# A change to a kernel

A Trainium2 kernel in raw Bass. Each change is traced through the code before it is run; then its result is given, and at the end why.

## The inputs

The reference program's inputs, by name, type and shape:

~~~text
x: float32 [16, 128, 512]
ctx_512: float32 [16, 128, 128]
L0_xattn_q_norm_w: float32 [512]
L0_xattn_k_norm_w: float32 [128]
L0_xattn_w_out: float32 [512, 512]
L0_ffn_w_up_q: int32 [2048, 512]
L0_ffn_w_up_scale: float32 [2048, 8]
L0_ffn_b_up: float32 [2048]
L0_ffn_w_up_lora_a: float32 [512, 16]
L0_ffn_w_up_lora_b: float32 [16, 2048]
L0_ffn_w_down_q: int32 [512, 2048]
L0_ffn_w_down_scale: float32 [512, 32]
L0_ffn_b_down: float32 [512]
L0_ffn_w_down_lora_a: float32 [2048, 16]
L0_ffn_w_down_lora_b: float32 [16, 512]
~~~

## The kernel

This version passes the check below. Parts that the changes do not touch are left out, as marked.

~~~python
from contextlib import ExitStack
import concourse.bass as bass
import numpy as np
from concourse import mybir
F32 = mybir.dt.float32
F32R = mybir.dt.float32r
F16 = mybir.dt.float16
I32 = mybir.dt.int32
ALU = mybir.AluOpType
ACT = mybir.ActivationFunctionType
AXX = mybir.AxisListType.X
P = 128
EPS = 1e-5
SCALE_STEPS = 17
XN_SCALE = 1024.0
W_TOP, A_TOP, X2_TOP = 2.0 ** 13, 2.0 ** 10, 2.0 ** 14
BIG = 1e30
BPB = 4
SLOTS = 32
BASE = (0, 5, 11, 17)
R_STATS, R_CENTRE, R_ROPE = 0, 1, 2
R_KTURN, R_QTURN = 2, 3
R_SCORES = (4, 5, 6, 7)
R_EXP = (5, 6, 7, 8)
R_PROBS = (6, 7, 8, 9)
# ... lines 26 to 32 stand in the diff
    CK = ctx.shape[2]
    HD, NG = 32, 4
    NN = C // HD // NG
    H = wuq.shape[0]
    R = wua.shape[1]
    KC, HC = C // P, H // P
    NBLK = B // BPB
    QB = 64
    SC = float(np.float32(1.0) / np.sqrt(np.float32(HD)))
    assert T == P and CK == P and NBLK == 4 and HC == 16 and KC == 4 and NN == 4
    with ExitStack() as es:
        def sb(name, shape, dt=F32):
            return es.enter_context(nc.sbuf_tensor(name, shape, dt))
        def sem(name):
            return es.enter_context(nc.semaphore(name))
        wu_hi, wu_lo = sb("wu_hi", [P, KC, H], F16), sb("wu_lo", [P, KC, H], F16)
        wd_hi, wd_lo = sb("wd_hi", [P, HC, C], F16), sb("wd_lo", [P, HC, C], F16)
        wo_hi, wo_lo = sb("wo_hi", [P, NN, C], F32R), sb("wo_lo", [P, NN, C], F32R)
# ... lines 51 to 58 left out
        wo_raw = low_area[:, 0:2048].rearrange("p (j c) -> p j c", c=C)
        a_nat = low_area[:, 3072:3072 + (KC + HC) * R]
        a_parts = (low_area[:, 3392:3392 + (KC + HC) * R * 3 // 2].bitcast(F16)
# ... lines 62 to 64 left out
        qw_bc, kw_bc = high_area[:, 2368:2368 + C], high_area[:, 2880:2880 + CK]
        relu = sb("relu", [P, 2, BPB * P])
        R3 = 3 * R
        b_up_in, b_dn_in = high_area[0:R3, 0:H], sb("b_dn_in", [R3, C])
        b_up3 = low_area[0:R3, 2048:3072].bitcast(F16)
        a_dn3 = relu[0:R3].rearrange("p a b -> p (a b)").bitcast(F16)
        a_up3, b_dn3 = sb("a_up3", [R3, C], F16), sb("b_dn3", [R3, C], F16)
# ... lines 72 to 75 left out
        cw, sw = sb("cw", [P, C]), sb("sw", [P, C])
        cwk, swk = sb("cwk", [P, CK]), sb("swk", [P, CK])
        tabs = sb("tabs", [P, 2 * P + 2 * HD])
        ident, mask = tabs[:, 0:P], tabs[:, P:2 * P]
        cos_s, sin_s = tabs[:, 2 * P:2 * P + HD], tabs[:, 2 * P + HD:]
# ... lines 81 to 90 left out
        b_nat = sb("b_nat", [HC, P])
# ... lines 92 to 102 left out
        s_up, s_dn = sb("s_up", [P, HC, C // QB]), sb("s_dn", [P, KC, H // QB])
        b_up = sb("b_up", [P, HC])
        tops, tops_all = sb("tops", [P, 8]), sb("tops_all", [P, 8])
        tmp = sb("tmp", [P, 16])
        kap = sb("kap", [P, 8])
        su, sd = sb("su", [P, 1]), sb("sd", [P, 1])
        def bank(name):
            return es.enter_context(nc.psum_tensor(name, [P, 512], F32))
        ff = [bank("ff0"), bank("ff1")]
        sbk = [bank("sb0"), bank("sb1")]
        tb = [bank("tb0"), bank("tb1")]
        pvb = bank("pvb")
        prb = bank("prb")
        norm_w_in = sem("norm_w_in")
        consts_in, scales_in, wout_in = sem("consts_in"), sem("scales_in"), sem("wout_in")
# ... lines 118 to 122 left out
        y_free = [sem(f"y_free{i}") for i in range(BPB)]
        tops_zero, tops_ready, tops_reduced = sem("tops_zero"), sem("tops_ready"), sem("tops_reduced")
        scale_steps, scales_ready = sem("scale_steps"), sem("scales_ready")
        tables_ready, pool_consts, diag_zero = sem("tables_ready"), sem("pool_consts"), sem("diag_zero")
        bias_scaled = sem("bias_scaled")
        a_high, a_low, b_high, b_low = sem("a_high"), sem("a_low"), sem("b_high"), sem("b_low")
        ident_cast, b_turned = sem("ident_cast"), sem("b_turned")
        a_turned, a_copied = sem("a_turned"), sem("a_copied")
        wo_ordered = sem("wo_ordered")
        wo_turned, wo_high, wo_low = sem("wo_turned"), sem("wo_high"), sem("wo_low")
# ... lines 133 to 152 left out
        wo_nat = y
        def after(eng, s, value):
            if not isinstance(value, int) or value > 0:
                eng.wait_ge(s, value)
        def halves(v, swap):
            v = v.rearrange("p (h s d) -> p h s d", s=2, d=HD // 2)
            return v[:, :, ::-1, :] if swap else v
        def scale_of(t):
            g, j = divmod(t, 4)
            v = s_up[:, t, :] if g < 4 else s_dn[:, j, 8 * (g - 4):8 * (g - 4) + 8]
            return v.unsqueeze(2).broadcast_to([P, 8, QB])
# ... lines 164 to 169 stand in the diff
        def _(sp):
            def load_batch(A, c):
                after(sp, x1_ready, 4 * A - 3 + c)
                sp.dma_start(xt[:, c, :], x[4 * A + c]).then_inc(x_in[c], 16)
                after(sp, heads_out, 4 * A - 3 + c)
                sp.dma_start(kvt[:, c, :], ctx[4 * A + c]).then_inc(kv_in[c], 16)
            def load_group(g):
                if g >= 4:
# ... lines 178 to 196 stand in the diff
            load_batch(0, 3)
            for g in range(4, 8):
                load_group(g)
            with sp.Fori(0, NBLK - 1) as i:
                for c in range(BPB):
                    load_batch(i + 1, c)
        @block.gpsimd
        def _(pool):
            pool.dma_start(b_up_flat, wub.rearrange("r (a c) -> (r a) c", a=P // R)).then_inc(b_flat_in, 16)
# ... lines 206 to 220 stand in the diff
                pool.wait_ge(wq_in[g % 4], 16 * (g // 4 + 1))
                pool.tensor_scalar(v, vi, -7.5, 1.0, ALU.add, ALU.mult).then_inc(deq_g1, 1)
                pool.wait_ge(deq_g1, t // 2 + 1)
# ... lines 224 to 230 stand in the diff
                    p = c % 2
                    if r in R_PROBS:
                        m = r - R_PROBS[0]
                        pool.wait_ge(inv_sums, 4 * (n - 1) + m + 1)
# ... lines 235 to 240 stand in the diff
                    p = c % 2
                    if r == R_STATS:
                        pool.wait_ge(kv_in[c], 16 * A + 16)
                        kv = kvt[:, c, :]
                        after(pool, k_turned, n - 1)
                        pool.tensor_tensor(k_cos[:], kv, cwk[:], ALU.mult).then_inc(k_parts, 1)
                        pool.tensor_tensor(halves(k_sin[:], False), halves(kv, True), halves(swk[:], False),
                                           ALU.mult).then_inc(k_parts, 1)
                        pool.wait_ge(k_parts, 2 * n)
                        pool.tensor_tensor(k_sum[:], k_cos[:], k_sin[:], ALU.add).then_inc(k_summed, 1)
                        pool.wait_ge(norm_args, 2 * n)
                        pool.tensor_tensor(inv[:, p, :], arg[:, p, :], minus_half[:], ALU.pow).then_inc(norms, 1)
                        pool.wait_ge(norms, n)
                        pool.wait_ge(k_summed, n)
                        pool.tensor_tensor(k[:], k_sum[:], inv[:, p, 1:2].broadcast_to([P, CK]), ALU.mult).then_inc(k_ready, 1)
                    if r == R_CENTRE:
                        pool.wait_ge(x_centred, n)
                        pool.tensor_tensor(t_cos[:], xc[:], cw[:], ALU.mult).then_inc(q_cos, 1)
                    if r == R_PROJ:
                        pool.wait_ge(arg2_ready, n)
                        pool.tensor_tensor(inv2[:, p:p + 1], arg2[:, p:p + 1], minus_half[:, 0:1],
                                           ALU.pow).then_inc(norm2, 1)
            def residual(F, c):
# ... lines 264 to 284 stand in the diff
        @block.scalar
        def _(act):
            act.dma_start(tabs[:], tabs_d).then_inc(consts_in, 16)
            act.dma_start(a_nat[:, 0:KC * R].rearrange("p (c r) -> p c r", r=R),
                          wua.rearrange("(c p) r -> p c r", p=P)).then_inc(scales_in, 16)
            act.dma_start(a_nat[:, KC * R:].rearrange("p (c r) -> p c r", r=R),
                          wda.rearrange("(c p) r -> p c r", p=P)).then_inc(scales_in, 16)
            act.dma_start(b_nat[:], bu.rearrange("(c p) -> c p", p=P)).then_inc(scales_in, 16)
            def order_wout():
                act.wait_ge(wout_in, 16)
                for j in range(KC):
                    act.activation(wo_nat[:, j, :].rearrange("p (n g d) -> p n g d", g=NG, d=HD),
                                   wo_raw[:, j, :].rearrange("p (g n d) -> p n g d", g=NG, d=HD),
# ... lines 298 to 313 stand in the diff
                    act.wait_ge(a_turned, i + 1)
                    act.activation(dst, ff[i % 2][0:R3, :].bitcast(F16)[:, 0:n], ACT.Copy).then_inc(a_copied, 1)
            def weights(s):
                act.wait_ge(w_turned, s + 1)
                dst = wu_hi[:, s % 4, 512 * (s // 4):512 * (s // 4) + 512] if s < 16 else wd_hi[:, s - 16, :]
                act.activation(dst, ff[s % 2][:], ACT.Copy).then_inc(w_high, 1)
            def attention(A, s):
                for c in range(BPB):
                    r = s - BASE[c]
                    n = 4 * A + c + 1
                    p = c % 2
                    if r == R_STATS:
                        act.wait_ge(kv_in[c], 16 * A + 16)
                        act.activation(sq_junk[:], kvt[:, c, :], ACT.Square, accum_out=ssq[:, p:p + 1]).then_inc(ctx_sq, 1)
                    if r == R_KTURN:
                        act.wait_ge(k_turned, n)
                        if isinstance(A, int) and c == 0:
                            act.wait_ge(diag_zero, 2)
                        for g in range(NG):
                            d = slice(HD * g, HD * g + HD)
                            last = act.activation(kD_hi[d, g, :], pvb[d, 0:P], ACT.Copy)
                        last.then_inc(k_high, 1)
                    if r == R_QTURN:
                        act.wait_ge(q_turned, n)
                        act.activation(qT_hi[:].rearrange("p n t -> p (n t)"), prb[:], ACT.Copy).then_inc(q_high, 1)
                    if r in R_PT:
                        m = r - R_PT[0]
                        act.wait_ge(probs_turned, 4 * (n - 1) + m + 1)
                        act.activation(prT[:, :, m, :], tb[m % 2][:].rearrange("p (g t) -> p g t", g=NG),
                                       ACT.Copy).then_inc(probsT, 1)
                    if r == R_PV:
                        act.wait_ge(heads_out, n)
                        act.activation(oT_hi[:].rearrange("p n t -> p (n t)"), pvb[:], ACT.Copy).then_inc(o_high, 1)
                    if s == TURN2[c]:
                        act.wait_ge(xn2_turned, n)
                        act.activation(xnT_hi[:, :, P * c:P * c + P], prb[:].rearrange("p (k t) -> p k t", k=KC),
                                       ACT.Copy, scale=XN_SCALE).then_inc(xn_high, 1)
                for c in range(BPB):
                    r = s - BASE[c]
                    n = 4 * A + c + 1
                    p = c % 2
                    if r in R_EXP:
                        m = r - R_EXP[0]
                        act.wait_ge(row_max, 4 * (n - 1) + m + 1)
                        for g in range(NG):
                            j = 4 * m + g
                            last = act.activation(pr[:, m, g, :], pr[:, m, g, :], ACT.Exp,
                                                  bias=nmax[:, p, j:j + 1], scale=-1.0,
                                                  accum_out=rsum[:, p, j:j + 1])
                        last.then_inc(exps, 1)
            def hidden(F, h):
# ... lines 365 to 367 left out
                act.activation(relu[:, h % 2, :], ff[h % 2][:], ACT.Relu, bias=b_up[:, h:h + 1],
                               scale=su[:]).then_inc(relu_done, 1)
                act.wait_ge(relu_done, 16 * F + h + 1)
                act.activation(x2_hi[:, h, :], relu[:, h % 2, :], ACT.Copy).then_inc(x2_high, 1)
            def store(F, t):
                act.wait_ge(down_read, 4 * F + 4 + t + 1)
                act.dma_start(out_v[4 * F + t], y[:, t, :]).then_inc(y_free[t], 16)
            def feed_forward(F, s):
                if 1 <= s <= 16:
                    hidden(F, s - 1)
# ... lines 378 to 383 stand in the diff
                    attention(0, s)
# ... lines 385 to 397 stand in the diff
                    feed_forward(i, s)
                    attention(i + 1, s)
                store(i, 3)
            for s in range(SLOTS):
                feed_forward(NBLK - 1, s)
            store(NBLK - 1, 3)
            for t in range(BPB):
                act.wait_ge(y_free[t], 16 * NBLK + 16)
        @block.tensor
        def _(pe):
            def turn(dst, src, **kw):
                return pe.matmul(dst, src, ident[0:src.shape[0], 0:src.shape[0]], is_transpose=True, **kw)
            def wout_turn(m):
                if m == 0:
                    pe.wait_ge(consts_in, 16)
                    pe.wait_ge(wo_ordered, KC)
# ... lines 414 to 429 stand in the diff
                                            a_parts[:, b].rearrange("p k r -> p (k r)"), ident16[:])
                    last.then_inc(a_turned, 1)
            def weights(s):
                if s < 2:
                    pe.wait_ge(a_copied, 3)
                elif s < 30:
                    pe.wait_ge(w_low, s - 1)
# ... lines 437 to 452 stand in the diff
                for t in range(4):
                    last = turn(ff[s % 2][:, P * t:P * t + P], stage[:, g % 4, t, P * j:P * j + P],
                                start=False, stop=(t == 3), skip_group_check=True)
                last.then_inc(w_turned, 1)
            def attention(A, s):
                for c in range(BPB):
                    r = s - BASE[c]
                    n = 4 * A + c + 1
                    if r == R_KTURN:
                        pe.wait_ge(k_ready, n)
                        if isinstance(A, int) and c == 0:
                            pe.wait_ge(consts_in, 16)
                        after(pe, o_low, 4 * A + before(PV_AT, s))
                        turn(pvb[:, 0:P], k[:], start=True, stop=True).then_inc(k_turned, 1)
                    if r == R_QTURN:
                        pe.wait_ge(q_ready, n)
                        after(pe, x1_ready, 4 * A + before(PROJ_AT, s))
                        after(pe, xn_low, 4 * A + before(TURN2, s))
                        for m in range(NN):
                            last = turn(prb[:, P * m:P * m + P], q[:, P * m:P * m + P], start=True, stop=True)
                        last.then_inc(q_turned, 1)
                    if r in R_SCORES:
                        m = r - R_SCORES[0]
# ... lines 476 to 481 stand in the diff
                            last = pe.matmul(sbk[m % 2][:], a[:, m, :], b[:].rearrange("p g t -> p (g t)"),
                                             start=(i == 0), stop=(i == 2))
                        last.then_inc(scores, 1)
# ... lines 485 to 492 stand in the diff
                        last.then_inc(probs_turned, 1)
                    if r == R_PV:
                        pe.wait_ge(probsT, 4 * n)
                        after(pe, o_low, n - 1)
                        for g in range(NG):
                            d = slice(HD * g, HD * g + HD)
                            last = pe.matmul(pvb[d, :], kvt[:, c, d], prT[:, g].rearrange("p n t -> p (n t)"),
                                             start=True, stop=True)
                        last.then_inc(heads_out, 1)
                    if r == R_PROJ:
                        pe.wait_ge(o_low, n)
                        after(pe, x1_ready, n - 1)
                        after(pe, xn_low, 4 * A + before(TURN2, s))
                        if isinstance(A, int) and c == 0:
                            pe.wait_ge(wo_low, NN)
                        terms = ((oT_hi, wo_hi), (oT_lo, wo_hi), (oT_hi, wo_lo))
                        for i, (a, b) in enumerate(terms):
                            for m in range(NN):
                                last = pe.matmul(prb[:], a[:, m, :], b[:, m, :],
                                                 start=(i == 0 and m == 0), stop=(i == 2 and m == NN - 1))
                        last.then_inc(projected, 1)
                    if s == TURN2[c]:
# ... lines 515 to 517 left out
                        for m in range(KC):
                            last = turn(prb[:, P * m:P * m + P], xn2[:, c % 2, P * m:P * m + P], start=True, stop=True)
                        last.then_inc(xn2_turned, 1)
            def feed_forward(F, s):
                if s < HC:
# ... lines 523 to 529 left out
                    for m in range(KC):
                        for i, (a, b) in enumerate(terms):
                            last = pe.matmul(ff[s % 2][:], a[:, m, P * s:P * s + P], b[:, m, :],
                                             start=(m == 0 and i == 0), stop=(m == KC - 1 and i == 2))
                    last.then_inc(up_done, 1)
                else:
                    t, part = divmod(s - HC, 4)
# ... lines 537 to 542 left out
                    for h in range(4 * part, 4 * part + 4):
                        if t == 0:
                            pe.wait_ge(x2_low, 16 * F + h + 1)
                        for i, (a, b) in enumerate(terms):
                            last = pe.matmul(ff[t % 2][:], a[:, h, P * t:P * t + P], b[:, h, :],
                                             start=(h == 0 and i == 0), stop=(h == HC - 1 and i == 2))
                    if part == 3:
                        last.then_inc(down_done, 1)
# ... lines 551 to 562 stand in the diff
            pe.wait_ge(w_low, 28)
            pe.wait_ge(down_read, 4)
            with pe.Fori(0, NBLK - 1) as i:
                for s in range(SLOTS):
                    attention(i + 1, s)
                    feed_forward(i, s)
            for s in range(SLOTS):
                feed_forward(NBLK - 1, s)
# ... lines 571 to 580 stand in the diff
                dve.wait_ge(scales_in, 16 * 5)
                dve.wait_ge(b_flat_in, 16 * 2)
                for j, v in enumerate((s_up[:].rearrange("p a b -> p (a b)"), s_dn[:].rearrange("p a b -> p (a b)"),
                                       a_nat[:, 0:KC * R], a_nat[:, KC * R:], b_up_flat, b_dn_flat, b_nat[:])):
                    dve.tensor_reduce(tops[0:v.shape[0], j:j + 1], v, AXX, ALU.max,
                                      apply_absolute_value=True).then_inc(tops_ready, 1)
# ... lines 587 to 629 stand in the diff
                dve.wait_ge(wq_in[g % 4], 16 * (g // 4 + 1))
                dve.scalar_tensor_tensor(stage[:, g % 4, j, :].rearrange("p (b c) -> p b c", c=QB),
                                         stage_i[:, g % 4, j, :].rearrange("p (b c) -> p b c", c=QB), -7.5,
                                         scale_of(t), ALU.add, ALU.mult).then_inc(deq_v, 1)
            def weights(s):
                dve.wait_ge(w_high, s + 1)
                cols = slice(512 * (s // 4), 512 * (s // 4) + 512)
# ... lines 637 to 643 stand in the diff
                    p = c % 2
                    if r in R_PROBS:
# ... lines 646 to 651 stand in the diff
                    p = c % 2
                    if r == R_STATS:
                        dve.wait_ge(x_in[c], 16 * A + 16)
                        dve.bn_stats(stats[:, p, :], xt[:, c, :]).then_inc(x_stats, 1)
                    if r == R_CENTRE:
                        dve.wait_ge(norms, n)
                        after(dve, q_cos, n - 1)
# ... lines 659 to 664 stand in the diff
                        dve.wait_ge(q_cos, n)
                        dve.wait_ge(q_sin, n)
                        after(dve, q_turned, n - 1)
                        dve.tensor_tensor(q[:].rearrange("p (n g d) -> p g n d", g=NG, d=HD),
# ... lines 669 to 674 stand in the diff
                        dve.scalar_tensor_tensor(pr[:, m], sbk[m % 2][:].rearrange("p (g t) -> p g t", g=NG), -SC,
                                                 mask.unsqueeze(1).broadcast_to([P, NG, P]),
                                                 ALU.mult, ALU.add).then_inc(masked, 1)
                        dve.wait_ge(masked, 4 * (n - 1) + m + 1)
                        dve.tensor_reduce(nmax[:, p, 4 * m:4 * m + 4], pr[:, m], AXX, ALU.min).then_inc(row_max, 1)
            def attention_late(A, s):
                for c in range(BPB):
                    r = s - BASE[c]
                    n = 4 * A + c + 1
                    p = c % 2
                    if r == R_STATS:
                        dve.wait_ge(ctx_sq, n)
                        dve.wait_ge(x_stats, n)
                        dve.tensor_scalar(arg[:, p, 1:2], ssq[:, p:p + 1], 1.0 / CK, EPS,
                                          ALU.mult, ALU.add).then_inc(norm_args, 1)
                        dve.bn_aggr(mv[:, p, :], stats[:, p, :]).then_inc(x_moments, 1)
                        dve.wait_ge(x_moments, n)
                        dve.tensor_scalar(arg[:, p, 0:1], mv[:, p, 1:2], 1.0 + EPS, EPS * EPS,
                                          ALU.mult, ALU.add).then_inc(norm_args, 1)
                    if r == R_KTURN:
# ... lines 695 to 697 left out
                        for g in range(NG):
                            d = slice(HD * g, HD * g + HD)
                            last = dve.tensor_tensor(kD_lo[d, g, :], pvb[d, 0:P], kD_hi[d, g, :].bitcast(F32),
# ... lines 701 to 712 left out
                    if r == R_PROJ:
# ... lines 714 to 722 left out
                        dve.tensor_scalar(arg2[:, p:p + 1], mv2[:, p, 1:2], EPS, None, ALU.add).then_inc(arg2_ready, 1)
                    if r == R_NORM2:
                        dve.wait_ge(norm2, n)
                        after(dve, xn2_turned, n - 2)
                        dve.tensor_scalar(xn2[:, p, :], x1[:, c, :], mv2[:, p, 0:1], inv2[:, p:p + 1],
                                          ALU.subtract, ALU.mult).then_inc(xn2_ready, 1)
                    if s == TURN2[c]:
                        dve.wait_ge(xn_high, n)
                        dve.scalar_tensor_tensor(xnT_lo[:, :, P * c:P * c + P], prb[:].rearrange("p (k t) -> p k t", k=KC),
                                                 XN_SCALE, xnT_hi[:, :, P * c:P * c + P],
                                                 ALU.mult, ALU.subtract).then_inc(xn_low, 1)
            def result(F, t):
                dve.wait_ge(down_done, 4 * F + t + 1)
                dve.wait_ge(y_base, 4 * F + t + 1)
                dve.scalar_tensor_tensor(y[:, t, :], ff[t % 2][:], sd[:], y[:, t, :],
                                         ALU.mult, ALU.add).then_inc(down_read, 1)
            def x2_lows(F, s):
                if 1 <= s <= 16:
# ... lines 741 to 767 stand in the diff
                result(i, 3)
            for s in range(SLOTS):
# ... lines 770 to 776 left out
def shape_tables(T=128, HD=32, theta=10000.0):
    f = np.float32
    inv_freq = f(1.0) / np.power(f(theta), np.arange(0, HD, 2, dtype=f) / f(HD)).astype(f)
# ... lines 780 to 799 left out
~~~

## The check

Each version is built for the chip and then run in the instruction-level simulator with its race detector on. The run must end, and the outputs must be finite and agree with the reference within bounds. A version can fail by a data race, a semaphore race, a deadlock, NaN or inf, wrong values, a read of memory that it has not written, or a refusal by the build. The simulator fills memory that was never written with NaN and refuses most reads of bytes that still belong to an earlier tile. The race detector takes semaphore waits and drains, with what follows from them, as order. Queue order serves between TensorE's matmuls and transposes, except in the row-tile case below; on another engine it does not order a compute instruction's write after an earlier compute instruction's read, whatever the distance. It also counts as data races, when nothing orders them, two engines on one PSUM bank and 32-partition quadrant, reads included; two matmuls from different row tiles of one tiling mode into one bank and quadrant; and two Pool instructions in which different Q7 cores both read or both write the same 16 partitions, the cores being counted from each operand's start partition. A wait on an engine's compute instruction covers its earlier compute instructions. Most reads of SBUF or PSUM bytes last written under another tensor's name are refused, padding included.

## Change 1, to the kernel above

~~~diff
--- before.py
+++ after.py
@@ -26,7 +26,9 @@
 R_PT = (7, 8, 9, 10)
 R_PV, R_PROJ, R_NORM2 = 11, 12, 13
 TURN2 = (16, 19, 25, 31)
-LAG = 6
+DEQ_LEAD = 5
+WOUT_AT = 3
+LAG = 3
 def build(nc, x, ctx, qw, kw, wo, wuq, wus, bu, wua, wub, wdq, wds, bd, wda, wdb,
           tabs_d, out):
     B, T, C = x.shape
@@ -164,6 +166,11 @@
         block = es.enter_context(nc.Block())
         def before(slots, s, itself=False):
             return sum(v < s or (itself and v == s) for v in slots)
+        b_pieces = ((b_up3[:, 0:512], b_up_in[:, 0:512], 4), (b_up3[:, 512:], b_up_in[:, 512:], 4),
+                    (b_dn3[:], b_dn_in[:], 5))
+        def tiles_to_dequantise(s):
+            t = s - LAG + DEQ_LEAD
+            return range(DEQ_LEAD - LAG + 2) if s == 1 else range(t, t + 1) if 1 < s and t < SLOTS else ()
         PV_AT = tuple(v + R_PV for v in BASE)
         PROJ_AT = tuple(v + R_PROJ for v in BASE)
         @block.sync
@@ -178,19 +185,19 @@
                     after(sp, w_turned, 4 * (g - 3))
                 src = wuq_v[g] if g < 4 else wdq_v[g - 4]
                 sp.dma_start(stage_i[:, g % 4], src).then_inc(wq_in[g % 4], 16)
+            sp.dma_start(s_up[:], wus.rearrange("(c p) b -> p c b", p=P)).then_inc(scales_in, 16)
+            sp.dma_start(s_dn[:], wds.rearrange("(c p) b -> p c b", p=P)).then_inc(scales_in, 16)
             load_batch(0, 0)
-            for src, dst in ((qw, qw_bc), (kw, kw_bc)):
+            for src, dst in ((kw, kw_bc), (qw, qw_bc)):
                 n = src.shape[0]
                 sp.dma_start(dst, src.rearrange("(a n) -> a n", a=1).broadcast_to([P, n])).then_inc(norm_w_in, 16)
-            sp.dma_start(s_up[:], wus.rearrange("(c p) b -> p c b", p=P)).then_inc(scales_in, 16)
-            sp.dma_start(s_dn[:], wds.rearrange("(c p) b -> p c b", p=P)).then_inc(scales_in, 16)
-            sp.dma_start(wo_raw, wo.rearrange("(j p) c -> p j c", p=P)).then_inc(wout_in, 16)
+            load_group(0)
             load_batch(0, 1)
-            load_group(0)
             for i in range(3):
                 sp.dma_start(b_up_in[R * i:R * i + R], wub).then_inc(b_in, 16)
                 sp.dma_start(b_dn_in[R * i:R * i + R], wdb).then_inc(b_in, 16)
             load_group(1)
+            sp.dma_start(wo_raw, wo.rearrange("(j p) c -> p j c", p=P)).then_inc(wout_in, 16)
             load_batch(0, 2)
             load_group(2)
             load_group(3)
@@ -206,15 +213,12 @@
             pool.dma_start(b_dn_flat, wdb.rearrange("r (a c) -> (r a) c", a=P // R)).then_inc(b_flat_in, 16)
             pool.dma_start(bd_bc[:], bd.rearrange("(a n) -> a n", a=1).broadcast_to([P, C])).then_inc(down_bias_in, 16)
             pool.memset(minus_half[:], -0.5).then_inc(pool_consts, 1)
-            pool.wait_ge(norm_w_in, 16 * 2)
-            pool.wait_ge(consts_in, 16)
-            for dst, w, tab, swap in ((cwk, kw_bc, cos_s, False), (swk, kw_bc, sin_s, True),
-                                      (cw, qw_bc, cos_s, False), (sw, qw_bc, sin_s, True)):
-                n = w.shape[1] // HD
-                pool.tensor_tensor(halves(dst[:], False), halves(w, swap),
-                                   tab.rearrange("p (s d) -> p s d", s=2).unsqueeze(1).broadcast_to([P, n, 2, HD // 2]),
-                                   ALU.mult).then_inc(tables_ready, 1)
-            pool.wait_ge(tables_ready, 4)
+            def rotary_tables(*tables):
+                for dst, w, tab, swap in tables:
+                    n = w.shape[1] // HD
+                    pool.tensor_tensor(halves(dst[:], False), halves(w, swap),
+                                       tab.rearrange("p (s d) -> p s d", s=2).unsqueeze(1).broadcast_to([P, n, 2, HD // 2]),
+                                       ALU.mult).then_inc(tables_ready, 1)
             def dequant(t):
                 g, j = divmod(t, 4)
                 v, vi = stage[:, g % 4, j, :], stage_i[:, g % 4, j, :]
@@ -224,7 +228,7 @@
                 pool.wait_ge(scales_ready, 2)
                 pool.tensor_tensor(v.rearrange("p (b c) -> p b c", c=QB), v.rearrange("p (b c) -> p b c", c=QB),
                                    scale_of(t), ALU.mult).then_inc(deq_g, 1)
-            def attention(A, s):
+            def probabilities(A, s):
                 for c in range(BPB):
                     r = s - BASE[c]
                     n = 4 * A + c + 1
@@ -235,6 +239,7 @@
                         pool.tensor_tensor(pr[:, m], pr[:, m],
                                            rinv[:, p, 4 * m:4 * m + 4].unsqueeze(2).broadcast_to([P, NG, P]),
                                            ALU.mult).then_inc(probs, 1)
+            def attention(A, s):
                 for c in range(BPB):
                     r = s - BASE[c]
                     n = 4 * A + c + 1
@@ -264,21 +269,29 @@
                 pool.wait_ge(x1_ready, 4 * F + c + 1)
                 pool.wait_ge(y_free[c], 16 * F + 16)
                 pool.tensor_tensor(y[:, c, :], x1[:, c, :], bd_bc[:], ALU.add).then_inc(y_base, 1)
+            pool.wait_ge(norm_w_in, 16 * 2)
+            pool.wait_ge(consts_in, 16)
+            rotary_tables((cwk, kw_bc, cos_s, False), (swk, kw_bc, sin_s, True))
+            pool.wait_ge(tables_ready, 2)
             attention(0, 0)
+            pool.wait_ge(tops_ready, 7)
+            pool.partition_all_reduce(tops_all[:], tops[:], P, bass.bass_isa.ReduceOp.max).then_inc(tops_reduced, 1)
+            rotary_tables((cw, qw_bc, cos_s, False), (sw, qw_bc, sin_s, True))
             for t in (kD_hi, kD_lo):
                 pool.memset(t[:].bitcast(F32), 0.0).then_inc(diag_zero, 1)
-            pool.wait_ge(tops_ready, 7)
-            pool.partition_all_reduce(tops_all[:], tops[:], P, bass.bass_isa.ReduceOp.max).then_inc(tops_reduced, 1)
+            pool.wait_ge(tables_ready, 4)
             for s in range(1, SLOTS + LAG):
+                probabilities(0, s)
+                for t in tiles_to_dequantise(s):
+                    if t % 2:
+                        dequant(t)
                 attention(0, s)
-                t = s - LAG + 4
-                if 0 <= t < SLOTS and t % 2:
-                    dequant(t)
             pool.wait_ge(down_bias_in, 16)
             with pool.Fori(0, NBLK - 1) as i:
                 for s in range(SLOTS):
                     if s < BPB:
                         residual(i, s)
+                    probabilities(i + 1, s)
                     attention(i + 1, s)
             for c in range(BPB):
                 residual(NBLK - 1, c)
@@ -298,16 +311,17 @@
                                    ACT.Copy).then_inc(wo_ordered, 1)
             def wout_high(m):
                 act.wait_ge(wo_turned, m + 1)
-                act.activation(wo_hi[:, m, :], ff[m % 2][:], ACT.Copy).then_inc(wo_high, 1)
+                act.activation(wo_hi[:, m, :], tb[m % 2][:], ACT.Copy).then_inc(wo_high, 1)
             def lora_high():
                 act.wait_ge(scale_steps, SCALE_STEPS)
-                for i in (0, 2):
-                    for cols, chunks, kx in ((slice(0, KC * R), slice(0, KC), 2), (slice(KC * R, None), slice(KC, None), 3)):
-                        act.activation(a_parts[:, chunks, i, :], a_nat[:, cols].rearrange("p (c r) -> p c r", r=R),
-                                       ACT.Identity, scale=kap[:, kx:kx + 1]).then_inc(a_high, 1)
+                for cols, chunks, kx in ((slice(0, KC * R), slice(0, KC), 2), (slice(KC * R, None), slice(KC, None), 3)):
+                    src = a_nat[:, cols].rearrange("p (c r) -> p c r", r=R)
+                    act.activation(a_parts[:, chunks, 0:3:2, :],
+                                   src.unsqueeze(2).broadcast_to([P, src.shape[1], 2, R]),
+                                   ACT.Identity, scale=kap[:, kx:kx + 1]).then_inc(a_high, 1)
                 act.wait_ge(b_in, 16 * 6)
-                act.activation(b_up3, b_up_in, ACT.Identity, scale=kap[0:R3, 4:5]).then_inc(b_high, 1)
-                act.activation(b_dn3[:], b_dn_in[:], ACT.Identity, scale=kap[0:R3, 5:6]).then_inc(b_high, 1)
+                for dst, src, kx in b_pieces:
+                    act.activation(dst, src, ACT.Identity, scale=kap[0:R3, kx:kx + 1]).then_inc(b_high, 1)
             def lora_copy():
                 for i, dst in enumerate((a_up3[:], a_dn3[:, 0:1024], a_dn3[:, 1024:2048])):
                     n = 1024 if i else 512
@@ -378,6 +392,8 @@
                 if s in (20, 24, 28):
                     store(F, (s - 20) // 4)
             for s in range(SLOTS + LAG + 1):
+                if s == 2:
+                    lora_copy()
                 if s > LAG:
                     weights(s - LAG - 1)
                 if s < SLOTS:
@@ -385,13 +401,12 @@
                 if s == 0:
                     act.wait_ge(consts_in, 16)
                     act.activation(ident16[:], ident, ACT.Copy).then_inc(ident_cast, 1)
+                if s == 1:
+                    lora_high()
+                if s == 2:
                     order_wout()
-                if 1 <= s <= NN:
-                    wout_high(s - 1)
-                if s == LAG - 3:
-                    lora_high()
-                if s == LAG - 1:
-                    lora_copy()
+                if WOUT_AT < s <= WOUT_AT + NN:
+                    wout_high(s - WOUT_AT - 1)
             act.wait_ge(bias_scaled, 1)
             with act.Fori(0, NBLK - 1) as i:
                 for s in range(SLOTS):
@@ -414,16 +429,14 @@
                 if m >= 2:
                     pe.wait_ge(wo_low, m - 1)
                 for j in range(KC):
-                    last = turn(ff[m % 2][:, P * j:P * j + P], wo_nat[:, j, P * m:P * m + P], start=True, stop=True)
+                    last = turn(tb[m % 2][:, P * j:P * j + P], wo_nat[:, j, P * m:P * m + P], start=True, stop=True)
                 last.then_inc(wo_turned, 1)
             def lora_turn():
                 pe.wait_ge(ident_cast, 1)
-                pe.wait_ge(a_high, 4)
+                pe.wait_ge(a_high, 2)
                 pe.wait_ge(a_low, 2)
                 for i, chunks in enumerate((range(0, 4), range(4, 12), range(12, 20))):
-                    if i < 2:
-                        pe.wait_ge(wo_low, i + 3)
-                    else:
+                    if i == 2:
                         pe.wait_ge(a_copied, 1)
                     for j, b in enumerate(chunks):
                         last = pe.transpose(ff[i % 2][0:R3, 64 * j:64 * j + 64].bitcast(F16),
@@ -437,16 +450,16 @@
                 else:
                     pe.wait_ge(down_read, s - 29)
                 g, j = divmod(s, 4)
-                if s == 0:
-                    pe.wait_ge(b_high, 2)
-                    pe.wait_ge(b_low, 2)
+                if s in (0, 4):
+                    pe.wait_ge(b_high, 1 if s == 0 else 3)
+                    pe.wait_ge(b_low, 1 if s == 0 else 3)
                 if s < 16:
                     a, b = a_up3[:, P * j:P * j + P], b_up3[:, 512 * g:512 * g + 512]
                 else:
                     a, b = a_dn3[:, P * (s - 16):P * (s - 16) + P], b_dn3[:]
                 lora = pe.matmul(ff[s % 2][:], a, b, start=True, stop=False, skip_group_check=True)
-                if s < BPB:
-                    lora.then_inc(y_free[s], 16)
+                if 8 <= s < 8 + BPB:
+                    lora.then_inc(y_free[s - 8], 16)
                 if j == 0:
                     pe.wait_ge(deq_v, 2 * g + 2)
                     pe.wait_ge(deq_g, 2 * g + 2)
@@ -476,6 +489,8 @@
                         if m == 0:
                             pe.wait_ge(q_low, n)
                             pe.wait_ge(k_low, n)
+                            if isinstance(A, int) and c == 0:
+                                pe.wait_ge(bias_scaled, 1)
                         after(pe, masked, 4 * (n - 1) + m - 1)
                         terms = ((qT_hi, kD_hi), (qT_lo, kD_hi), (qT_hi, kD_lo))
                         for i, (a, b) in enumerate(terms):
@@ -485,8 +500,8 @@
                     if r in R_PT:
                         m = r - R_PT[0]
                         pe.wait_ge(probs, 4 * (n - 1) + m + 1)
-                        if isinstance(A, int) and c == 0 and m == 0:
-                            pe.wait_ge(bias_scaled, 1)
+                        if isinstance(A, int) and c == 0 and m < 2:
+                            pe.wait_ge(wo_low, NN - 1 + m)
                         after(pe, probsT, 4 * (n - 1) + m - 1)
                         for g in range(NG):
                             last = turn(tb[m % 2][:, P * g:P * g + P], pr[:, m, g, :], start=True, stop=True)
@@ -551,12 +566,12 @@
             for s in range(SLOTS + LAG):
                 if s < SLOTS:
                     attention(0, s)
-                if s < NN:
-                    wout_turn(s)
-                if s == 2:
+                if WOUT_AT <= s < WOUT_AT + NN:
+                    wout_turn(s - WOUT_AT)
+                if s == 1:
                     pe.wait_ge(scales_in, 16 * 5)
-                    turn(tb[0][:, 0:HC], b_nat[:], start=True, stop=True).then_inc(b_turned, 1)
-                if s == LAG - 2:
+                    turn(sbk[0][:, 0:HC], b_nat[:], start=True, stop=True).then_inc(b_turned, 1)
+                if s == 1:
                     lora_turn()
                 if s >= LAG:
                     weights(s - LAG)
@@ -571,10 +586,11 @@
         @block.vector
         def _(dve):
             step = [0]
-            def link(ins):
+            def link(ins, wait=True):
                 step[0] += 1
                 ins.then_inc(scale_steps, 1)
-                dve.wait_ge(scale_steps, step[0])
+                if wait:
+                    dve.wait_ge(scale_steps, step[0])
             def find_tops():
                 dve.memset(tops[:], 0.0).then_inc(tops_zero, 1)
                 dve.wait_ge(tops_zero, 1)
@@ -587,43 +603,42 @@
             def find_scales():
                 dve.wait_ge(tops_reduced, 1)
                 lora, deq, wtop, wpow, ytop, atop, apow = (tmp[:, 2 * i:2 * i + 2] for i in range(7))
-                link(dve.tensor_tensor(lora, tops_all[:, 2:4], tops_all[:, 4:6], ALU.mult))
-                link(dve.tensor_scalar(deq, tops_all[:, 0:2], 7.5, 1e-30, ALU.mult, ALU.add))
+                link(dve.tensor_tensor(lora, tops_all[:, 2:4], tops_all[:, 4:6], ALU.mult), wait=False)
+                link(dve.tensor_scalar(deq, tops_all[:, 0:2], 7.5, 1e-30, ALU.mult, ALU.add), wait=False)
                 link(dve.tensor_scalar(atop, tops_all[:, 2:4], 1e-30, None, ALU.add))
                 link(dve.scalar_tensor_tensor(wtop, lora, float(R), deq, ALU.mult, ALU.add))
                 link(dve.scalar_tensor_tensor(ytop[:, 0:1], wtop[:, 0:1], float(C), tops_all[:, 6:7], ALU.mult, ALU.add))
-                for dst, src in ((wpow, wtop), (apow, atop), (ytop[:, 1:2], ytop[:, 0:1])):
-                    link(dve.tensor_scalar(dst.bitcast(I32), src.bitcast(I32), 0x7F800000, None, ALU.bitwise_and))
-                link(dve.reciprocal(kap[:, 0:2], wpow))
-                link(dve.reciprocal(kap[:, 2:4], apow))
+                for dst, src, wait in ((wpow, wtop, False), (apow, atop, False), (ytop[:, 1:2], ytop[:, 0:1], True)):
+                    link(dve.tensor_scalar(dst.bitcast(I32), src.bitcast(I32), 0x7F800000, None, ALU.bitwise_and), wait)
+                link(dve.reciprocal(kap[:, 0:2], wpow), wait=False)
+                link(dve.reciprocal(kap[:, 2:4], apow), wait=False)
                 link(dve.reciprocal(kap[:, 6:7], ytop[:, 1:2]))
-                link(dve.tensor_scalar(kap[:, 0:2], kap[:, 0:2], W_TOP, None, ALU.mult))
-                link(dve.tensor_scalar(kap[:, 2:4], kap[:, 2:4], A_TOP, None, ALU.mult))
+                link(dve.tensor_scalar(kap[:, 0:2], kap[:, 0:2], W_TOP, None, ALU.mult), wait=False)
+                link(dve.tensor_scalar(kap[:, 2:4], kap[:, 2:4], A_TOP, None, ALU.mult), wait=False)
                 link(dve.tensor_scalar(kap[:, 6:7], kap[:, 6:7], X2_TOP, None, ALU.mult))
-                link(dve.scalar_tensor_tensor(kap[:, 4:6], kap[:, 0:2], 1.0 / A_TOP, apow, ALU.mult, ALU.mult))
-                link(dve.tensor_scalar(su[:], wpow[:, 0:1], kap[:, 6:7], 1.0 / (W_TOP * XN_SCALE), ALU.mult, ALU.mult))
-                link(dve.tensor_scalar(sd[:], wpow[:, 1:2], ytop[:, 1:2], 1.0 / (W_TOP * X2_TOP), ALU.mult, ALU.mult))
+                link(dve.scalar_tensor_tensor(kap[:, 4:6], kap[:, 0:2], 1.0 / A_TOP, apow, ALU.mult, ALU.mult), wait=False)
+                link(dve.tensor_scalar(su[:], wpow[:, 0:1], kap[:, 6:7], 1.0 / (W_TOP * XN_SCALE), ALU.mult, ALU.mult), wait=False)
+                link(dve.tensor_scalar(sd[:], wpow[:, 1:2], ytop[:, 1:2], 1.0 / (W_TOP * X2_TOP), ALU.mult, ALU.mult), wait=False)
                 for v, kx in ((s_up[:], kap[:, 0:1]), (s_dn[:], kap[:, 1:2])):
                     dve.tensor_scalar(v, v, kx, None, ALU.mult).then_inc(scales_ready, 1)
                 assert step[0] == SCALE_STEPS
                 dve.wait_ge(b_turned, 1)
-                dve.tensor_scalar(b_up[:], tb[0][:, 0:HC], kap[:, 6:7], None, ALU.mult).then_inc(bias_scaled, 1)
+                dve.tensor_scalar(b_up[:], sbk[0][:, 0:HC], kap[:, 6:7], None, ALU.mult).then_inc(bias_scaled, 1)
                 dve.wait_ge(scales_ready, 2)
             def lora_low():
-                dve.wait_ge(a_high, 4)
+                dve.wait_ge(a_high, 2)
                 for cols, chunks, kx in ((slice(0, KC * R), slice(0, KC), 2), (slice(KC * R, None), slice(KC, None), 3)):
                     dve.scalar_tensor_tensor(a_parts[:, chunks, 1, :], a_nat[:, cols].rearrange("p (c r) -> p c r", r=R),
                                              kap[:, kx:kx + 1], a_parts[:, chunks, 0, :],
                                              ALU.mult, ALU.subtract).then_inc(a_low, 1)
-                dve.wait_ge(b_high, 2)
                 rows = slice(2 * R, R3)
-                dve.scalar_tensor_tensor(b_up3[rows], b_up_in[rows], kap[rows, 4:5], b_up3[rows],
-                                         ALU.mult, ALU.subtract).then_inc(b_low, 1)
-                dve.scalar_tensor_tensor(b_dn3[rows], b_dn_in[rows], kap[rows, 5:6], b_dn3[rows],
-                                         ALU.mult, ALU.subtract).then_inc(b_low, 1)
+                for i, (dst, src, kx) in enumerate(b_pieces):
+                    dve.wait_ge(b_high, i + 1)
+                    dve.scalar_tensor_tensor(dst[rows], src[rows], kap[rows, kx:kx + 1], dst[rows],
+                                             ALU.mult, ALU.subtract).then_inc(b_low, 1)
             def wout_low(m):
                 dve.wait_ge(wo_high, m + 1)
-                dve.tensor_tensor(wo_lo[:, m, :], ff[m % 2][:], wo_hi[:, m, :].bitcast(F32),
+                dve.tensor_tensor(wo_lo[:, m, :], tb[m % 2][:], wo_hi[:, m, :].bitcast(F32),
                                   ALU.subtract).then_inc(wo_low, 1)
             def dequant(t):
                 g, j = divmod(t, 4)
@@ -637,7 +652,7 @@
                 hi, lo = ((wu_hi[:, s % 4, cols], wu_lo[:, s % 4, cols]) if s < 16 else
                           (wd_hi[:, s - 16, :], wd_lo[:, s - 16, :]))
                 dve.tensor_tensor(lo, ff[s % 2][:], hi, ALU.subtract).then_inc(w_low if s < 28 else down_read, 1)
-            def attention_early(A, s):
+            def inverse_sums(A, s):
                 for c in range(BPB):
                     r = s - BASE[c]
                     n = 4 * A + c + 1
@@ -646,6 +661,7 @@
                         m = r - R_PROBS[0]
                         dve.wait_ge(exps, 4 * (n - 1) + m + 1)
                         dve.reciprocal(rinv[:, p, 4 * m:4 * m + 4], rsum[:, p, 4 * m:4 * m + 4]).then_inc(inv_sums, 1)
+            def attention_early(A, s):
                 for c in range(BPB):
                     r = s - BASE[c]
                     n = 4 * A + c + 1
@@ -659,6 +675,8 @@
                         dve.tensor_scalar(xc[:], xt[:, c, :], mv[:, p, 0:1], inv[:, p, 0:1],
                                           ALU.subtract, ALU.mult).then_inc(x_centred, 1)
                         dve.wait_ge(x_centred, n)
+                        if isinstance(A, int) and c == 0:
+                            dve.wait_ge(tables_ready, 4)
                         dve.tensor_tensor(halves(t_sin[:], False), halves(xc[:], True), halves(sw[:], False),
                                           ALU.mult).then_inc(q_sin, 1)
                     if r == R_ROPE:
@@ -669,6 +687,10 @@
                                           t_cos[:].rearrange("p (g n d) -> p g n d", g=NG, d=HD),
                                           t_sin[:].rearrange("p (g n d) -> p g n d", g=NG, d=HD),
                                           ALU.add).then_inc(q_ready, 1)
+                for c in range(BPB):
+                    r = s - BASE[c]
+                    n = 4 * A + c + 1
+                    p = c % 2
                     if r in R_SCORES:
                         m = r - R_SCORES[0]
                         dve.wait_ge(scores, 4 * (n - 1) + m + 1)
@@ -741,27 +763,30 @@
                     h = s - 1
                     dve.wait_ge(x2_high, 16 * F + h + 1)
                     dve.tensor_tensor(x2_lo[:, h, :], relu[:, h % 2, :], x2_hi[:, h, :], ALU.subtract).then_inc(x2_low, 1)
-            for s in range(SLOTS + LAG + 1):
+            for s in range(SLOTS + LAG + 2):
+                if s < SLOTS:
+                    inverse_sums(0, s)
+                if s == 1:
+                    find_scales()
+                if s > LAG + 1:
+                    weights(s - LAG - 2)
+                for t in tiles_to_dequantise(s):
+                    if t % 2 == 0:
+                        dequant(t)
                 if s < SLOTS:
                     attention_early(0, s)
                     attention_late(0, s)
                 if s == 0:
                     find_tops()
-                if 1 <= s <= NN:
-                    wout_low(s - 1)
-                if s == LAG - 4:
-                    find_scales()
-                if s == LAG - 3:
+                if s == 1:
                     lora_low()
-                t = s - LAG + 4
-                if 0 <= t < SLOTS and t % 2 == 0:
-                    dequant(t)
-                if s > LAG:
-                    weights(s - LAG - 1)
+                if WOUT_AT < s <= WOUT_AT + NN:
+                    wout_low(s - WOUT_AT - 1)
             with dve.Fori(0, NBLK - 1) as i:
                 for s in range(SLOTS):
                     if s in (20, 24, 28):
                         result(i, (s - 20) // 4)
+                    inverse_sums(i + 1, s)
                     attention_early(i + 1, s)
                     x2_lows(i, s)
                     attention_late(i + 1, s)
~~~

### Trace

1. The diff in order.
 - Constants: DEQ_LEAD 5, WOUT_AT 3, LAG from 6 to 3; new `b_pieces` and `tiles_to_dequantise`.
 - SP: `s_up`/`s_dn` loads first, `kw` before `qw`, group 0 earlier, `wo_raw` later.
 - Pool: rotary tables split 2 + 2 around `attention(0, 0)` and the all-reduce; `probabilities` split out; dequant moved.
 - Act: `wout_high` reads `tb`; `a_high` now reaches 2 and `b_high` 3; `lora_copy` at s=2, `lora_high` at s=1, `order_wout` at s=2.
 - PE: W_out turns go into `tb` from s=3; the `b_nat` turn goes into `sbk[0]` at s=1; `lora_turn` at s=1; waits on `wo_low`, `bias_scaled`, `b_high`, `b_low` moved; `y_free` comes from tiles 8 to 11.
 - DVE: some `link` calls lose their wait; `b_up` reads `sbk[0]`; `inverse_sums` split out; setup work and `weights` re-slotted.

2. `tiles_to_dequantise`: s=1 gives `range(4)`, so tiles 0..3. s=2 gives t=4, s=16 gives 18, s=29 gives 31, s=30 gives none. All 32 tiles appear once, even ones on DVE and odd ones on Pool. PE `weights(4)` runs at s=7 and needs `deq_v` and `deq_g` at 4, which means tiles up to 7, issued by s=5. The last, `weights(28)`, runs at s=31 and needs tile 31 from s=29. The lead holds.

3. Do the start-up waits form a cycle? Pool `attention(0, 0)` needs `norm_args` 2 from DVE slot 0. `find_tops` follows there and gives `tops_ready` 7. Pool then reduces, and DVE at s=1 enters `find_scales`. That needs `b_turned` from PE slot 1, which precedes `lora_turn`. Act `lora_high` waits for `scale_steps` 17, all issued before the `b_turned` wait. `lora_turn` at i=2 needs `a_copied` 1, which comes from Act at s=2, after `lora_high`; that in turn needs `scale_steps` 17 and `b_in`. DVE `lora_low` waits for `b_high` 1, 2, 3, which Act supplies without asking DVE for anything more. DVE tiles 0 and 2 need `wq_in[0]`, whose load SP issues with no wait. No cycle.

4. Do the unwaited links leave a read exposed? Step 3 waits for count 3, covering `lora` and `deq`. Steps 6 and 7 are unwaited, while step 8 waits for 8 before the reciprocals. Steps 9 and 10 are covered by 11, and 12 and 13 by 14. Steps 15, 16 and 17 read `kap[:, 0:2]`, `kap[:, 6:7]`, `apow`, `wpow` and `ytop`, all complete by 14. Act waits for 17 before using `kap[:, 4:6]`. There are still 17 steps.

5. `tb` banks. `wout_turn(m)` for m=0..3 runs at PE s=3..6, and m=2, 3 wait for `wo_low` 1 and 2. The first attention use of `tb[0]` is R_PT m=0 at s=7, which waits for `wo_low` 3; `tb[1]` at s=8 waits for 4. The DVE reads, and the Act reads that `wo_high` puts before them, are complete by then. This closes.

6. `sbk[0]`. It is written by the `b_nat` turn at s=1 and read by DVE for `b_up`. The first scores come at s=4 after `pe.wait_ge(bias_scaled, 1)`. The bank reuse closes.

7. `y`, under the name `wo_nat`. The last W_out turn is at PE s=6. `y_free` is incremented by the matmuls of tiles 8 to 11, at s=11 to 14. The Trainium skill's TensorE page states that matmuls complete in program order, so the count covers the turns, and `residual` waits for 16.

8. Who orders the operands of the moved `b_nat` turn? The helper is `pe.matmul(dst, src, ident[0:src.shape[0], 0:src.shape[0]], is_transpose=True, **kw)` with no wait. For `b_nat` of shape [16, 128] it reads `ident[0:16, 0:16]`, part of `tabs`. `tabs` is written by `act.dma_start(tabs[:], tabs_d).then_inc(consts_in, 16)`.

9. PE's stream before that turn by hand. At s=0, `attention(0, 0)` has r=0 for c=0 and negative r for the others, so no branch fires; `WOUT_AT <= 0` is false, `s >= LAG` is false. At s=1, r=1 for c=0: R_KTURN is 2, so nothing fires. Then `pe.wait_ge(scales_in, 16 * 5)`, then the turn. The `consts_in` waits on PE stand in `wout_turn(0)`, now at s=3, and in the R_KTURN branch at s=2. `ident_cast` is awaited in `lora_turn`, after this turn. Before the change `wout_turn(0)` ran at s=0 and supplied the wait for the turn at s=2.

10. Could `scales_in` at 80 imply that `tabs` has landed? Its five increments come from the DMAs of `s_up`, `s_dn`, the two parts of `a_nat`, and `b_nat`. None is issued after a wait on `consts_in`: Act issues `tabs` and then its three with no wait, and SP issues its two at its start. The Trainium skill's DMA page says completion is not FIFO per issuing engine and that only the full count shows that a transfer's data has landed. Act's and Pool's later waits on `consts_in` reach PE only through later waits, such as those on `ident_cast` or k/q work. The DMA write of `tabs` and the PE read of `ident` are therefore unordered.

11. Remaining rotary place: `cw` and `sw` are now written after `attention(0, 0)`. Pool waits for `tables_ready` 4 before `t_cos`, and DVE waits for 4 before reading `sw`. `cwk` and `swk` are covered by the wait for 2. The pieces `b_up3[:, 0:512]` and `[:, 512:]` are awaited at tiles 0 and 4, counts 1 and 3; tile 4 is the first to read past column 512, and tile 16 the first to read `b_dn3`. These close.

12. Forecast: start-up order, banks and counts hold, but the identity read at PE s=1 lacks any ordering after the `tabs` DMA. The missing edge is there on every schedule, whatever the timing delivers, so a race detector that credits only waits should report it.

Verdict before the run: it fails with a data race (chance of passing: 4 in 100).

### Result

The version passed the check.

## Why change 1 passed

A near version read memory that it had not written, or went out of bounds:

~~~text
RuntimeError: Attempt to read data for sbuf tensor sw (id: 24) accessed memory that's uninitialized
~~~

From that version to this one:

~~~diff
--- before.py
+++ after.py
@@ -393,4 +393,6 @@
                     store(F, (s - 20) // 4)
             for s in range(SLOTS + LAG + 1):
+                if s == 2:
+                    lora_copy()
                 if s > LAG:
                     weights(s - LAG - 1)
@@ -403,5 +405,4 @@
                     lora_high()
                 if s == 2:
-                    lora_copy()
                     order_wout()
                 if WOUT_AT < s <= WOUT_AT + NN:
@@ -675,4 +676,6 @@
                                           ALU.subtract, ALU.mult).then_inc(x_centred, 1)
                         dve.wait_ge(x_centred, n)
+                        if isinstance(A, int) and c == 0:
+                            dve.wait_ge(tables_ready, 4)
                         dve.tensor_tensor(halves(t_sin[:], False), halves(xc[:], True), halves(sw[:], False),
                                           ALU.mult).then_inc(q_sin, 1)
~~~

The easiest break is the query table. Pool now writes `cw` and `sw` only after `attention(0, 0)` and the all-reduce, yet that call already produces the first `norms`. `dve.wait_ge(norms, n)` therefore no longer implies that the tables exist. `dve.wait_ge(tables_ready, 4)`, ahead of the `t_sin` product, closes this. The near version lacks it, and its message names `sw` as uninitialized.

The near version also put `lora_copy()` after `attention(0, 2)` on Act. By the code, Act would wait for `k_turned` 1 while PE waited in `lora_turn` for `a_copied` 1. By the code that is a deadlock, but the run of the near version reported the read of `sw` instead. Here `lora_copy()` comes first.

The identity read at PE s=1 is ordered too. `scales_in` 80 needs the full counts of all five transfers, and three of them follow `tabs` on Act's queue. The Trainium skill's DMA page gives the order: each engine's increment lands only after that engine's earlier writes. The last transfer, `b_nat`, has 16 as its slowest dimension, so it uses all 16 engines.

The trace in hindsight. Step 10 went wrong: "The DMA write of `tabs` and the PE read of `ident` are therefore unordered." It required a wait on `consts_in` before a `scales_in` transfer was issued, and took "not FIFO per issuing engine" as final. That page's counterexample is a later transfer on one engine. It also says increments are strongly ordered behind earlier writes of the same SDMA engine. `b_nat[:]`, with `(c p) -> c p` and 16 chunks, spans all 16, and 80 is the complete total. Step 12 inherited the error and called it certain on every schedule.

Step 3 reached the right answer incompletely: it never asked whether Act meets `act.wait_ge(k_turned, n)` before `lora_copy()` at s=2. The printed order, `lora_copy()` ahead of `attention(0, s)`, settles it. Step 11 did find the `tables_ready` wait that the near version lacks.

To carry over. When table setup is split around the first pipeline stage, check each consumer for a wait that counts the moved writes. Before calling an earlier DMA on the same queue unordered, work out how many engines the awaited later DMA uses and whether its full count is required.
